# A change to a kernel

A Trainium2 kernel in raw Bass. Each change is traced through the code before it is run; then its result is given, and at the end why.

## The inputs

From the reference program:

~~~python
kernel_name = 'mk_decoder_postln_d2_seqx_r8_4d0361'
~~~

The reference program's inputs, by name, type and shape:

~~~text
x: float32 [4, 256, 128]
ctx_1024: float32 [4, 256, 128]
L0_attn_Wq: float32 [128, 1024]
L0_attn_bq: float32 [1024]
L0_attn_Wk: float32 [128, 1024]
L0_attn_bk: float32 [1024]
L0_attn_Wv: float32 [128, 1024]
L0_attn_bv: float32 [1024]
L0_attn_Wo: float32 [1024, 128]
L0_attn_bo: float32 [128]
L0_xattn_Wq: float32 [128, 1024]
L0_xattn_Wkv: float32 [128, 2048]
L0_xattn_Wo: float32 [1024, 128]
L0_xattn_null_kv: float32 [2, 64]
L0_xattn_q_scale: float32 [64]
L0_xattn_k_scale: float32 [64]
L0_xattn_ln_in_g: float32 [128]
L0_xattn_ln_in_b: float32 [128]
L0_xattn_ln_ctx_g: float32 [128]
L0_xattn_ln_ctx_b: float32 [128]
L0_xattn_ln_out_g: float32 [128]
L0_xattn_ln_out_b: float32 [128]
L0_ffn_ln1_g: float32 [128]
L0_ffn_ln1_b: float32 [128]
L0_ffn_ln2_g: float32 [128]
L0_ffn_ln2_b: float32 [128]
L0_ffn_Wq: float32 [128, 128]
L0_ffn_bq: float32 [128]
L0_ffn_Wk: float32 [128, 128]
L0_ffn_bk: float32 [128]
L0_ffn_Wv: float32 [128, 128]
L0_ffn_bv: float32 [128]
L0_ffn_Wp: float32 [128, 128]
L0_ffn_bp: float32 [128]
L0_ffn_gate_W: float32 [128, 8]
L0_ffn_gate_b: float32 [8]
L0_ffn_exp_W1: float32 [8, 128, 512]
L0_ffn_exp_b1: float32 [8, 512]
L0_ffn_exp_W2: float32 [8, 512, 128]
L0_ffn_exp_b2: float32 [8, 128]
L1_attn_Wq: float32 [128, 128]
L1_attn_bq: float32 [128]
L1_attn_Wk: float32 [128, 128]
L1_attn_bk: float32 [128]
L1_attn_Wv: float32 [128, 128]
L1_attn_bv: float32 [128]
L1_ffn_w1_w: float32 [512, 128]
L1_ffn_w1_s: float32 [512]
L1_ffn_w2_w: float32 [512, 128]
L1_ffn_w2_s: float32 [512]
L1_ffn_h1_w: float32 [512, 512]
L1_ffn_h1_s: float32 [512]
L1_ffn_h2_w: float32 [512, 512]
L1_ffn_h2_s: float32 [512]
L1_ffn_w3_w: float32 [128, 512]
L1_ffn_w3_s: float32 [128]
~~~

## The kernel

This version passes the check below. Parts that the changes do not touch are left out, as marked.

~~~python
from contextlib import ExitStack
import concourse.bass as bass
from concourse import mybir
F32 = mybir.dt.float32
BF16 = mybir.dt.bfloat16
I32 = mybir.dt.int32
U32 = mybir.dt.uint32
ALU = mybir.AluOpType
ACT = mybir.ActivationFunctionType
AX = mybir.AxisListType
B, S, D = 4, 256, 128
P = 128
NC = B * S // P
CB = S // P
H, A = 16, 64
PAIRS = H // 2
HD = D // H
E, FF = 8, 4 * D
# ... lines 19 to 47 left out
    def step(self, ins):
        self.done(ins)
        self.eng.wait_ge(self.sem, self.n)
def decoder(nc, t):
    ctx = ExitStack()
    with ctx:
        def sb(name, shape, dt=F32):
            return ctx.enter_context(nc.sbuf_tensor(name, shape, dt))
        def sem(name):
            return ctx.enter_context(nc.semaphore(name))
        RING = 4
        ring = ctx.enter_context(nc.psum_tensor("ring", [P, RING, 512], F32))
        ptb = ctx.enter_context(nc.psum_tensor("ptb", [P, CB, 512], F32))
        obank = ctx.enter_context(nc.psum_tensor("obank", [P, 512], F32))
        misc = ctx.enter_context(nc.psum_tensor("misc", [P, 512], F32))
# ... lines 63 to 66 left out
        ident = sb("ident", [P, P])
        CONSTS = [-0.5, LN_EPS, float(A) ** 0.5, -float(A) ** 0.5]
        const = sb("const", [P, len(CONSTS), 64])
        C_wq, C_wk, C_wv, C_wp = [sb("C_w" + n, [P, D]) for n in "qkvp"]
        M_gw, M_b2 = sb("M_gw", [P, E]), sb("M_b2", [E, D])
# ... lines 72 to 74 left out
        def col(name, i=0, lo=0, hi=P):
            o = COLS[name][0] + i
            return cols[lo:hi, o:o + 1]
# ... lines 78 to 86 left out
        xn_all = sb("xn_all", [P, NC * P])
        hat = sb("hat", [P, NC, D])
# ... lines 89 to 94 left out
        def take(shape):
            lo, n = taken[0], 1
            for d in shape[1:]:
                n *= d
            taken[0] += n
            assert taken[0] <= ARENA
            names = "abcd"[:len(shape) - 1]
            return arena[0:shape[0], lo:lo + n].rearrange(f"p ({' '.join(names)}) -> p {' '.join(names)}",
                                                          **dict(zip(names, shape[1:])))
# ... lines 104 to 107 left out
        ksq, qsq = take([P, CB * H, A]), take([P, PAIRS, S])
        ktok = [take([P, CB, H * A]) for i in range(2)]
        qT_all = [take([P, PAIRS, S]) for i in range(2)]
        vtok = [take([P, CB, H * A]) for i in range(2)]
# ... lines 112 to 118 stand in the diff
        ssn = take([P, 2, 8 * PAIRS])
        rqt = take([P, 4 * PAIRS])
        negmax, sums, rsum, prq, nrq, snr, mins, pn, pnarg = [take([P, 2, PAIRS, CB, 2]) for i in range(9)]
# ... lines 122 to 128 left out
        loadN = sem("loadN")
# ... lines 130 to 142 left out
        NP = 2 * B * PAIRS
# ... lines 144 to 148 left out
        for bb in range(2 * B):
            s0, b, cross = PAIRS * bb, bb % B, bb >= B
# ... lines 151 to 183 left out
        cst, ring_done, ring_free = sem("cst"), sem("ring_done"), sem("ring_free")
        misc_done, misc_free = sem("misc_done"), sem("misc_free")
        max_ready, norm_done, ssn_ready = sem("max_ready"), sem("norm_done"), sem("ssn_ready")
        load_first, bo_added = sem("load_first"), sem("bo_added")
        pt_done, pt_free, o_done, o_free = sem("pt_done"), sem("pt_free"), sem("o_done"), sem("o_free")
# ... lines 189 to 194 left out
        null_ss, null_pow, null_ready, consts_ready = sem("null_ss"), sem("null_pow"), sem("null_ready"), sem("consts_ready")
        wide_dve, wide_pool = sem("wide_dve"), sem("wide_pool")
        def pool_ln(pool, ch, n, dst, src):
# ... lines 198 to 201 left out
            for c in range(CB):
                ins = nc.gpsimd.tensor_scalar(dst[:, c, :], src[:, c, :], lmv[:, i, c, 0:1], lrs[:, i, c:c + 1], ALU.subtract, ALU.mult)
            return ins
        G = 4
# ... lines 206 to 217 stand in the diff
        qTc, kTc = take([P, 2, S]), take([P, 2, S])
        kzn = take([P, 2, G, S])
        vtn = take([P, 2, CB, H, VW])
        oT4 = [take([P, S]) for i in range(2)]
        pr = take([P, PR, G, SW])
        prT = [take([P, G, CB, S]) for i in range(2)]
        oN, oTn = take([P, 2, CB, D]), take([P, 2, S])
        nmax, nrs = take([P, NGR, 8]), take([P, NGR, 8])
        x1 = take([P, 2, CB, D])
        lmv2, lve2, lrs2 = take([P, B, CB, 2]), take([P, B, CB]), take([P, B, CB])
# ... lines 228 to 237 left out
        wT = take([E, NC * P])
        FIRST = -3
        C_AT = NP + 2
        CSTEPS = NGR + CT + 6
        c_extras = {s: [] for s in range(FIRST, CSTEPS)}
# ... lines 243 to 276 stand in the diff
        steps = []
        for u in range(U):
            steps.append(("mid", u, 0))
            if u:
                steps.append(("out", u - 1, 0))
# ... lines 282 to 286 left out
        before = {e: [] for e in steps + [("end", 0, 0)]}
# ... lines 288 to 346 left out
        with nc.Block() as block:
            @block.sync
            def _(sp):
# ... lines 350 to 368 left out
                for dst, src in [(D_w[:, :], t["D_w"]), (ctxT[:, :, :], t["ctxT"].rearrange("b p s -> p b s")),
                                 (F_w1[:, :], t["F_w1"]), (F_w2[:, :], t["F_w2"]), (F_h1[:, :, :], t["F_h1"]),
                                 (F_h2[:, :, :], t["F_h2"]), (F_w3[:, :, :], t["F_w3"])]:
                    sp.dma_start(dst, src).then_inc(loadF, 16)
# ... lines 373 to 378 left out
            @block.scalar
            def _(act):
                act.dma_start(cols[:, :], t["cols"]).then_inc(loadC, 16)
# ... lines 382 to 389 stand in the diff
                        for r in range(G):
                            if r % 2 == 0:
                                act.wait_ge(c_max, 2 * s + r // 2 + 1)
                            nc.scalar.activation(pr[:, s % PR, r, 0:P], ring[:, r, 0:P], ACT.Exp, bias=nmax[:, s, r:r + 1], scale=-1.0)
                            nc.scalar.activation(pr[:, s % PR, r, P:SW], ring[:, r, P:SW], ACT.Exp, bias=nmax[:, s, G + r:G + r + 1],
                                                 scale=-1.0).then_inc(c_ring_free, 1)
                    if CT <= s < NGR + CT:
                        g = s - CT
                        n = TU * g + 2
                        act.wait_ge(c_pt_done, n + 1)
                        if g >= 2:
                            act.wait_ge(c_o_done, g - 1)
                        nc.scalar.copy(prT[g % 2][:, 2:4, :, P:S].rearrange("p h k q -> p (h k) q"),
                                       ptb[:, n % 2, :].rearrange("p (h q) -> p h q", q=P)).then_inc(c_pt_act, 1)
                    if CT < s <= NGR + CT:
# ... lines 405 to 431 stand in the diff
                        if kind == "gate":
                            act.wait_ge(gap_ready, hf + 1)
                            nc.scalar.activation(e2[:, HT * hf:HT * hf + HT], gap[:, HT * hf:HT * hf + HT], ACT.Exp).then_inc(e2_ready, 1)
                        elif kind == "mix":
                            act.wait_ge(d_arg, hf + 1)
                            t0, t1 = [HB * k * (HB * k + 1) // 2 for k in (hf, hf + 1)]
                            nc.scalar.activation(sc[:, t0:t1, :], sc[:, t0:t1, :], ACT.Exp, scale=float(HD) ** -0.5).then_inc(d_exp, 1)
# ... lines 439 to 457 left out
                    elif kind in ("hid1", "hid2"):
                        n = t_ring_at[kind, u, i]
                        dst, s = (f_b, "F_h1") if kind == "hid1" else (f_a, "F_h2")
                        act.wait_ge(t_ring_done, n + 1)
                        nc.scalar.activation(dst[:, u, i, :], ring[:, n % RING, :], ACT.Gelu, scale=col(s, i)).then_inc(t_ring_free, 1)
                for s in range(STEPS):
# ... lines 464 to 467 left out
                    if TL + 2 <= s < NP + TL + 2:
# ... lines 469 to 471 left out
                        if bb >= 2 and q == 0:
                            act.wait_ge(misc_done, misc_at["out", bb - 2, CB - 1] + 1)
                        if bb < B:
                            nc.scalar.activation(oT[bb % 2][:, q, :], obank[:, 0:S], ACT.Identity, bias=col("A_bv", q)).then_inc(o_free, 1)
                        else:
                            nc.scalar.copy(oT[bb % 2][:, q, :], obank[:, 0:S]).then_inc(o_free, 1)
                    if s < NP:
                        q = s % PAIRS
# ... lines 480 to 493 stand in the diff
                            act.wait_ge(misc_done, misc_at[e] + 1)
                            nc.scalar.copy(pnT[:, :], misc[0:H, 0:S]).then_inc(misc_free, 1)
                    if 1 <= s <= NP:
                        g = s - 1
                        bb, q = g // PAIRS, g % PAIRS
                        i = bb % 2
                        act.wait_ge(max_ready, g + 1)
                        if g >= 4:
# ... lines 502 to 511 stand in the diff
                    for e in ring_extras[s]:
                        kind, b, r = e
                        src = ring[:, ring_at[e] % RING, :]
                        act.wait_ge(ring_done, ring_at[e] + 1)
                        c, hf = r // 2, r % 2
                        if kind == "V":
                            if b >= 2 and r == 0:
                                act.wait_ge(o_done, PAIRS * (b - 1))
                            nc.scalar.copy(vtok[b % 2][:, c, hf * 512:(hf + 1) * 512], src).then_inc(ring_free, 1)
# ... lines 521 to 544 left out
            def _(pe):
                def ring_bank(key):
                    n = ring_at[key]
                    if n >= RING:
                        pe.wait_ge(ring_free, n - RING + 1)
                    return ring[:, n % RING, :]
                def misc_bank(key):
                    if misc_at[key]:
                        pe.wait_ge(misc_free, misc_at[key])
                pe.wait_ge(load_first, 48)
                def t_bank(key):
                    n = t_ring_at[key]
                    if n >= RING:
                        pe.wait_ge(t_ring_free, n - RING + 1)
# ... lines 559 to 564 stand in the diff
                        pe.wait_ge(kz_pool, 2 * b + q // 2 + 1)
                        if s == 0:
                            pe.wait_ge(ring_free, len(ring_at))
                        for c, cols_c in enumerate((slice(0, P), slice(P, SW))):
                            for r in range(G):
                                if s >= 1 and c == 0:
                                    pe.wait_ge(c_ring_free, G * (s - 1) + r + 1)
                                lanes = slice(RG * r, RG * (r + 1))
                                nc.tensor.matmul(ring[:, r, cols_c], qTc[lanes, b % 2, c * P:(c + 1) * P], kzn[lanes, b % 2, q, 0:(c + 1) * P],
                                                 start=c == 0, stop=c == 1, skip_group_check=True)
                        for r in range(G):
# ... lines 576 to 604 stand in the diff
                        pe.wait_ge(c_pt_free, 2 * (g + 1))
                        pe.wait_ge(c_pt_act, g + 1)
# ... lines 607 to 613 stand in the diff
                            for j in range(G):
# ... lines 615 to 652 stand in the diff
                        if f not in x_at:
                            continue
# ... lines 655 to 661 stand in the diff
                            pe.wait_ge(wts_ready, hf + 1)
                            for j in range(HT):
                                ins = nc.tensor.transpose(bank[0:E, j * P:(j + 1) * P], wts[:, HT * hf + j, :], ident[:, :])
# ... lines 665 to 720 left out
                    elif kind in ("hid1", "hid2"):
                        hf = u
                        w, src = (F_h1, f_a) if kind == "hid1" else (F_h2, f_b)
# ... lines 724 to 745 left out
                for s in range(STEPS):
                    if s < NP:
# ... lines 748 to 754 left out
                        if bb < B:
                            xb = xTa[:, bb * S:(bb + 1) * S]
                            nc.tensor.matmul(misc[:, 0:S], A_wq[:, q * P:(q + 1) * P], xb, start=True, stop=True)
                            ins = nc.tensor.matmul(misc[:, S:2 * S], A_wk[:, q * P:(q + 1) * P], xb, start=True, stop=True)
                        else:
                            if q == 0:
                                pe.wait_ge(khat_ready, 4 * (bb - B + 1))
                            for c in range(CB):
                                ins = nc.tensor.transpose(misc[:, c * P:(c + 1) * P], ktok[bb % 2][:, c, q * P:(q + 1) * P], ident[:, :])
                        ins.then_inc(misc_done, 1)
                    if 1 <= s <= NP:
                        g = s - 1
# ... lines 767 to 775 stand in the diff
                            misc_bank(e)
                            pe.wait_ge(pnt_ready, b + 1)
                            for c in range(CB):
                                ins = nc.tensor.transpose(misc[0:H, c * P:(c + 1) * P], pnt[:, c, :], ident[:, :])
                            ins.then_inc(misc_done, 1)
# ... lines 781 to 793 left out
                        elif kind in ("X", "CX"):
                            misc_bank(e)
                            pe.wait_ge(xhat_ready if kind == "X" else c_hat_ready, b + 1)
                            for c in range(CB):
                                ins = nc.tensor.transpose(misc[:, c * P:(c + 1) * P], xhat[:, c, :], ident[:, :])
                            ins.then_inc(misc_done, 1)
                        elif kind == "C":
                            misc_bank(e)
                            pe.wait_ge(chat, 4 * b + 4)
                            for i in range(4):
                                ins = nc.tensor.transpose(misc[:, i * P:(i + 1) * P], hat[:, 4 * b + i, :], ident[:, :])
# ... lines 805 to 811 stand in the diff
                            ins.then_inc(misc_done, 1)
                    if TL <= s < NP + TL:
                        g = s - TL
# ... lines 815 to 817 left out
                        for c in range(CB):
                            if g >= 1:
                                pe.wait_ge(pt_free, CB * (g - 1) + c + 1)
# ... lines 821 to 851 left out
                    for e in ring_extras[s]:
                        kind, b, r = e
                        c, hf = r // 2, r % 2
                        if kind == "V":
                            pe.wait_ge(loadW["A_wv" if b < B else "B_wkv"], 16)
                            j = (b % B) * CB + c
                            src = (xTa if b < B else cn_all)[:, j * P:(j + 1) * P]
# ... lines 859 to 883 left out
                    tail_step(step)
            @block.vector
            def _(dve):
# ... lines 887 to 895 stand in the diff
                lns = [0]
                def ln_begin(src):
                    i = lns[0] % 2
                    for c in range(CB):
                        ins = nc.vector.bn_stats(lst[:, c, :], src[:, c, :])
# ... lines 901 to 905 left out
                c_ch = Chain(dve, c_dve_steps)
# ... lines 907 to 950 left out
                def mix(hf):
                    dve.wait_ge(d_exp, hf + 1)
                    i0, i1 = HB * hf, HB * hf + HB
# ... lines 954 to 972 left out
                    t_ch.step(nc.vector.tensor_tensor(xh, att[:, i0:i1, :].rearrange("p i (c d) -> p (i c) d", c=CB), xh, ALU.add))
                def narrow_step(s):
                    if 0 <= s < NGR:
                        for r in (0, 2):
# ... lines 977 to 1017 stand in the diff
                                                    rowb("C_bp", CB), ALU.add).then_inc(misc_free, 1)
                            dve.wait_ge(misc_free, misc_at[e] + 1)
                            c_ch.step(nc.vector.tensor_tensor(x1[:, b % 2, :, :], y[:, :, :], xb, ALU.add))
                            nc.vector.tensor_tensor(xb, x1[:, b % 2, :, :], xb, ALU.add)
# ... lines 1022 to 1024 left out
                            for c in range(CB):
                                ins = nc.vector.bn_aggr(lmv2[:, b, c, :], st[:, c, :])
                            ins.then_inc(c_var, 1)
                        elif kind == "X2":
                            nc.vector.tensor_scalar(xn_all[:, b * S:(b + 1) * S], misc[:, 0:S], col("C_ln2_g"), col("C_ln2_b"), ALU.mult,
                                                    ALU.add).then_inc(misc_free, 1)
                        elif kind == "GATE":
                            nc.vector.tensor_tensor(logits[:, CB * b:CB * b + CB, :], misc[:, 0:CB * E].rearrange("p (c e) -> p c e", c=CB),
                                                    rowb("M_gb", CB), ALU.add).then_inc(misc_free, 1)
                def tail_step(step):
                    for f in before[step]:
                        kind, hf, i = f
                        xh = x_res[:, HT * hf:HT * hf + HT, :]
                        if f in x_at:
                            if kind == "gate1":
# ... lines 1040 to 1095 left out
                for s in range(STEPS):
# ... lines 1097 to 1105 left out
                    if norm:
# ... lines 1107 to 1109 left out
                        dve.wait_ge(ring_free, ring_at["S", g, CB - 1] + 1)
# ... lines 1111 to 1114 left out
                    if top_:
                        g1 = s - 1
                        b1, q1 = g1 // PAIRS, g1 % PAIRS
                        i1 = b1 % 2
# ... lines 1119 to 1130 stand in the diff
                            reduced = ch.mark(ins)
                    if norm and bb >= B:
                        ch.after(summed)
                        inverted = ch.mark(nc.vector.reciprocal(rsum[:, i, q, :, :], sums[:, i, q, :, :]))
# ... lines 1135 to 1161 left out
                    for e in misc_extras[s]:
# ... lines 1163 to 1174 left out
                        elif kind in ("X", "CX"):
                            gain, bias = ("B_in_g", "B_in_b") if kind == "X" else ("C_ln1_g", "C_ln1_b")
# ... lines 1177 to 1186 left out
                    for e in dve_extras[s]:
                        kind, b = e
                        xb = x_res[:, CB * (b % B):CB * (b % B) + CB, :]
# ... lines 1190 to 1198 left out
                            nc.vector.tensor_scalar(col("C_bq"), col("C_bq"), -float(HD) ** -0.5, None, ALU.mult)
# ... lines 1200 to 1240 left out
            def _(pool):
# ... lines 1242 to 1271 left out
                c_ch = Chain(pool, c_pool_steps)
# ... lines 1273 to 1276 left out
                def narrow_step(s):
                    if s == FIRST:
                        c_ch.step(nc.gpsimd.memset(vtn[:, :, :, :, HD:], 0.0))
                        nc.gpsimd.memset(vtn[:, :, :, :, HD], 1.0).then_inc(c_ones, 1)
                    if -1 <= s < NGR - 1 and (s + 1) % NG == 0:
                        b = (s + 1) // NG
                        pool.wait_ge(misc_free, misc_at["QK", b] + 1)
                        if b >= 2:
                            pool.wait_ge(c_ring_done, G * NG * (b - 1))
# ... lines 1286 to 1292 stand in the diff
                            nc.gpsimd.tensor_tensor(lrs2[:, b, :], lve2[:, b, :], half[:, 0:CB], ALU.pow).then_inc(c_rstd, 1)
                def tail_step(step):
                    for f in before[step]:
# ... lines 1296 to 1300 left out
                for s in range(STEPS):
                    for kind, b, r in misc_extras[s]:
                        if kind == "out" and r == CB - 1:
                            xb = x_res[:, CB * (b % B):CB * (b % B) + CB, :]
# ... lines 1305 to 1312 left out
                    for kind, b in dve_extras[s]:
# ... lines 1314 to 1324 left out
                        if kind in ("xnorm", "cnorm", "norm2"):
                            xb = x_res[:, CB * (b % B):CB * (b % B) + CB, :]
# ... lines 1327 to 1399 left out
~~~

## The check

Each version is built for the chip and then run in the instruction-level simulator with its race detector on. The run must end, and the outputs must be finite and agree with the reference within bounds. A version can fail by a data race, a semaphore race, a deadlock, NaN or inf, wrong values, a read of memory that it has not written, or a refusal by the build. The simulator fills memory that was never written with NaN and refuses most reads of bytes that still belong to an earlier tile.

## Change 1, to the kernel above

~~~diff
--- before.py
+++ after.py
@@ -112,7 +112,7 @@
         B_wo = take([P, PAIRS, D])
         kss, krn = take([P, CB * H]), take([P, CB * H])
         qT = [take([P, S]) for i in range(2)]
-        kz = [take([P, 2, S]) for i in range(2)]
+        kT = [take([P, S]) for i in range(2)]
         probs = [take([P, CB, 2, S]) for i in range(4)]
         probsT = [take([P, 2, CB, S]) for i in range(2)]
         oT = [take([P, PAIRS, S]) for i in range(2)]
@@ -206,12 +206,11 @@
         NG = H // G
         NGR = B * NG
         CT = 1
-        tiles = [(range(0, 4), 0), (range(0, 2), 1), (range(2, 4), 1)]
         PR = 3
         VW = 32
         RG = P // G
         SW = P + S
-        TU = len(tiles)
+        TU = 3
         loadF = sem("loadF")
         loadE = [sem(f"loadE{e}") for e in range(E)]
         taken[0] = 0
@@ -243,34 +242,44 @@
         c_dve = {s: [] for s in range(FIRST, CSTEPS)}
         for b in range(B):
             s0 = NG * b
-            c_extras[s0 - (3 if b < B - 1 else 2)].insert(0, ("QK", b))
-            c_extras[s0 - 1].insert(0, ("V", b))
+            late = int(b < B - 1)
+            c_extras[s0 - 2 - late].append(("QK", b))
+            c_extras[s0 - 2].append(("V", b))
             c_extras[s0 + NG + CT + 2].append(("OT", b))
             c_extras[s0 + NG + CT + 3].append(("OUT", b))
             c_dve[s0 + NG + CT + 4].append(("hat", b))
+        for b in range(B):
             late = int(b < B - 1)
-            c_extras[s0 + NG + CT + 4 + late].append(("X2", b))
-            c_extras[s0 + NG + CT + 5 + late].append(("GATE", b))
-        (c_ring_done, c_ring_free, c_max, c_pt_done, c_pt_free, c_pt_act, c_o_done, c_o_free, c_ot_done, c_ot_free, c_ones, kz_pool,
+            c_extras[NG * b + NG + CT + 4 + late].append(("X2", b))
+            c_extras[NG * b + NG + CT + 5 + late].append(("GATE", b))
+        c_first = {s: [e for e in c_extras[s] if e[0] in ("QK", "V", "OT")] for s in c_extras}
+        c_then = {s: [e for e in c_extras[s] if e[0] in ("OUT", "X2", "GATE")] for s in c_extras}
+        (c_ring_done, c_ring_free, c_max, c_pt_done, c_pt_free, c_pt_act, c_o_done, c_o_free, c_ones, kz_pool,
          c_var, c_rstd, c_xhat, c_dve_steps, c_pool_steps) = map(sem, [
-             "c_ring_done", "c_ring_free", "c_max", "c_pt_done", "c_pt_free", "c_pt_act", "c_o_done", "c_o_free", "c_ot_done", "c_ot_free", "c_ones",
-             "kz_pool", "c_var", "c_rstd", "c_xhat", "c_dve_steps", "c_pool_steps"])
+             "c_ring_done", "c_ring_free", "c_max", "c_pt_done", "c_pt_free", "c_pt_act", "c_o_done", "c_o_free", "c_ones", "kz_pool",
+              "c_var", "c_rstd", "c_xhat", "c_dve_steps", "c_pool_steps"])
         ring_at, misc_at = {}, {}
+        def count_narrow(s):
+            for e in c_first[s]:
+                misc_at[e] = len(misc_at)
+            if 0 <= s - CT - 2 < NGR:
+                misc_at["tr", s - CT - 2] = len(misc_at)
+            for e in c_then[s]:
+                misc_at[e] = len(misc_at)
         for s in range(STEPS):
             if s < NP:
                 misc_at["pair", s] = len(misc_at)
             if 1 <= s <= NP:
-                for c in range(CB):
-                    ring_at["S", s - 1, c] = len(ring_at)
+                for h in range(2):
+                    ring_at["S", s - 1, h] = len(ring_at)
             for e in misc_extras[s]:
                 misc_at[e] = len(misc_at)
             for e in ring_extras[s]:
                 ring_at[e] = len(ring_at)
-            for e in c_extras.get(s - C_AT, []):
-                misc_at[e] = len(misc_at)
+            if s - C_AT >= FIRST:
+                count_narrow(s - C_AT)
         for s in range(STEPS - C_AT, CSTEPS):
-            for e in c_extras[s]:
-                misc_at[e] = len(misc_at)
+            count_narrow(s)
         U = 2 * E
         HT = NC // 2
         HB = B // 2
@@ -382,8 +391,25 @@
                 act.dma_start(A_wk[:, 0:2 * P], t["A_wk"][:, 0:2 * P]).then_inc(load_first, 16)
                 act.wait_ge(cst, 3)
                 nc.scalar.activation(scrap[:, :], const[:, 0, 0:1], ACT.Exp)
-                act.wait_ge(consts_ready, 2)
+                act.wait_ge(consts_ready, 1)
                 def narrow_step(s):
+                    for e in c_first[s]:
+                        kind, b = e
+                        act.wait_ge(misc_done, misc_at[e] + 1)
+                        if kind == "QK":
+                            if b >= 2:
+                                act.wait_ge(kz_pool, 2 * (b - 1))
+                            nc.scalar.activation(kTc[:, b % 2, :], misc[:, S:2 * S], ACT.Identity, bias=col("C_bk"))
+                            ins = nc.scalar.activation(qTc[:, b % 2, :], misc[:, 0:S], ACT.Identity, bias=col("C_bq"),
+                                                       scale=-float(HD) ** -0.5)
+                        elif kind == "V":
+                            act.wait_ge(c_ones, 1)
+                            if b >= 2:
+                                act.wait_ge(c_o_done, NG * (b - 1))
+                            ins = nc.scalar.copy(vtn[:, b % 2, :, :, 0:HD], misc[:, 0:S].rearrange("p (c h d) -> p c h d", c=CB, d=HD))
+                        else:
+                            ins = nc.scalar.activation(oTn[:, b % 2, :], misc[:, 0:S], ACT.Identity, bias=col("C_bv"))
+                        ins.then_inc(misc_free, 1)
                     if 0 <= s < NGR:
                         if s >= PR:
                             act.wait_ge(c_pt_done, TU * (s - PR + 1))
@@ -405,27 +431,8 @@
                         g = s - CT - 1
                         act.wait_ge(c_o_done, g + 1)
                         if g >= 2:
-                            act.wait_ge(c_ot_done, g - 1)
+                            act.wait_ge(misc_done, misc_at["tr", g - 2] + 1)
                         nc.scalar.copy(oT4[g % 2][:, :], obank[:, 0:S]).then_inc(c_o_free, 1)
-                    for e in c_extras[s]:
-                        kind, b = e
-                        if kind in ("QK", "V", "OT"):
-                            act.wait_ge(misc_done, misc_at[e] + 1)
-                        if kind == "QK":
-                            if b >= 2:
-                                act.wait_ge(kz_pool, 2 * (b - 1))
-                            nc.scalar.activation(kTc[:, b % 2, :], misc[:, S:2 * S], ACT.Identity, bias=col("C_bk"))
-                            ins = nc.scalar.activation(qTc[:, b % 2, :], misc[:, 0:S], ACT.Identity, bias=col("C_bq"),
-                                                       scale=-float(HD) ** -0.5)
-                        elif kind == "V":
-                            act.wait_ge(c_ones, 1)
-                            if b >= 2:
-                                act.wait_ge(c_o_done, NG * (b - 1))
-                            ins = nc.scalar.copy(vtn[:, b % 2, :, :, 0:HD], misc[:, 0:S].rearrange("p (c h d) -> p c h d", c=CB, d=HD))
-                        elif kind == "OT":
-                            ins = nc.scalar.activation(oTn[:, b % 2, :], misc[:, 0:S], ACT.Identity, bias=col("C_bv"))
-                        if kind in ("QK", "V", "OT"):
-                            ins.then_inc(misc_free, 1)
                 def tail_step(step):
                     for f in before[step]:
                         kind, hf, i = f
@@ -480,14 +487,11 @@
                         act.wait_ge(misc_done, misc_at["pair", s] + 1)
                         if s >= 2:
                             act.wait_ge(ring_done, ring_at["S", s - 2, 1] + 1)
-                        lo, hi = slice(0, A), slice(A, P)
                         if s < B * PAIRS:
                             nc.scalar.activation(qT[s % 2][:, :], misc[:, 0:S], ACT.Identity, bias=col("A_bq", q), scale=-float(A) ** -0.5)
-                            nc.scalar.activation(kz[s % 2][lo, 0, :], misc[lo, S:2 * S], ACT.Identity, bias=col("A_bk", q, 0, A))
-                            ins = nc.scalar.activation(kz[s % 2][hi, 1, :], misc[hi, S:2 * S], ACT.Identity, bias=col("A_bk", q, A, P))
+                            ins = nc.scalar.activation(kT[s % 2][:, :], misc[:, S:2 * S], ACT.Identity, bias=col("A_bk", q))
                         else:
-                            nc.scalar.copy(kz[s % 2][lo, 0, :], misc[lo, 0:S])
-                            ins = nc.scalar.copy(kz[s % 2][hi, 1, :], misc[hi, 0:S])
+                            ins = nc.scalar.copy(kT[s % 2][:, :], misc[:, 0:S])
                         ins.then_inc(misc_free, 1)
                     for e in misc_extras[s]:
                         if e[0] == "pnT":
@@ -502,10 +506,10 @@
                             act.wait_ge(pt_done, CB * (g - 3))
                         if bb >= B:
                             nc.scalar.activation(pn[:, i, q, :, :], pnarg[:, i, q, :, :], ACT.Exp)
-                        for c in range(CB):
-                            for h in range(2):
+                        for h in range(2):
+                            for c in range(CB):
                                 ins = nc.scalar.activation(
-                                    probs[g % 4][:, c, h, :], ring[:, ring_at["S", g, c] % RING, h * S:(h + 1) * S], ACT.Exp,
+                                    probs[g % 4][:, c, h, :], ring[:, ring_at["S", g, h] % RING, c * S:(c + 1) * S], ACT.Exp,
                                     bias=negmax[:, i, q, c, h:h + 1], scale=-1.0 if bb < B else nrq[:, i, q, c, h:h + 1],
                                     accum_out=sums[:, i, q, c, h:h + 1])
                             ins.then_inc(ring_free, 1)
@@ -559,6 +563,52 @@
                     else:
                         pe.wait_ge(c_ring_free, G * NGR)
                     return ring[:, n % RING, :]
+                def narrow_tiles(g, u):
+                    n = TU * g + u
+                    if u == 0:
+                        pe.wait_ge(c_ring_free, G * (g + 1))
+                    if g == 0 and u < 2:
+                        pe.wait_ge(pt_free, CB * NP)
+                    elif u == 1:
+                        pe.wait_ge(c_pt_act, g)
+                    else:
+                        pe.wait_ge(c_pt_free, 2 * g + u // 2)
+                    for k in range(4):
+                        r, lo = (k, 0) if u == 0 else (2 * (u - 1) + k // 2, P + k % 2 * P)
+                        ins = nc.tensor.transpose(ptb[:, n % 2, k * P:(k + 1) * P], pr[:, g % PR, r, lo:lo + P], ident[:, :])
+                    ins.then_inc(c_pt_done, 1)
+                def narrow_extra(e, s):
+                    kind, b = e
+                    if misc_at[e]:
+                        pe.wait_ge(misc_free, misc_at[e])
+                    xb = xn_all[:, b * S:(b + 1) * S]
+                    if s == FIRST:
+                        pe.wait_ge(loadN, 96)
+                    if kind == "QK":
+                        nc.tensor.matmul(misc[:, 0:S], C_wq[:, :], xb, start=True, stop=True)
+                        ins = nc.tensor.matmul(misc[:, S:2 * S], C_wk[:, :], xb, start=True, stop=True)
+                    for c in range(CB):
+                        xc = xn_all[:, b * S + c * P:b * S + (c + 1) * P]
+                        out = misc[:, c * P:(c + 1) * P]
+                        if kind == "V":
+                            ins = nc.tensor.matmul(out, xc, C_wv[:, :], start=True, stop=True)
+                        elif kind == "OT":
+                            if c == 0:
+                                pe.wait_ge(misc_free, misc_at["tr", NG * (b + 1) - 1] + 1)
+                            ins = nc.tensor.transpose(out, oN[:, b % 2, c, :], ident[:, :])
+                        elif kind == "OUT":
+                            if c == 0:
+                                pe.wait_ge(misc_free, misc_at["OT", b] + 1)
+                            ins = nc.tensor.matmul(out, oTn[:, b % 2, c * P:(c + 1) * P], C_wp[:, :], start=True, stop=True)
+                        elif kind == "X2":
+                            if c == 0:
+                                pe.wait_ge(c_xhat, b + 1)
+                            ins = nc.tensor.transpose(out, hat[:, CB * b + c, :], ident[:, :])
+                        elif kind == "GATE":
+                            if c == 0:
+                                pe.wait_ge(misc_free, misc_at["X2", b] + 1)
+                            ins = nc.tensor.matmul(misc[:, c * E:(c + 1) * E], xc, M_gw[:, :], start=True, stop=True)
+                    ins.then_inc(misc_done, 1)
                 def narrow_step(s):
                     if 0 <= s < NGR:
                         b, q = s // NG, s % NG
@@ -576,29 +626,8 @@
                             nc.tensor.matmul(ring[:, r, :].rearrange("p (x k) -> p x k", k=P)[:, 0:3:2, :], identb[:, :],
                                              causal[:, :].unsqueeze(1).broadcast_to([P, 2, P]), start=False, stop=True,
                                              skip_group_check=True).then_inc(c_ring_done, 1)
-                    for u, (heads, c) in enumerate(tiles):
-                        if CT <= s < NGR + CT:
-                            g = s - CT
-                            n = TU * g + u
-                            if u == 0:
-                                pe.wait_ge(c_ring_free, G * (g + 1))
-                            if g == 0 and u < 2:
-                                pe.wait_ge(pt_free, CB * NP)
-                            elif u == 1:
-                                pe.wait_ge(c_pt_act, g)
-                            else:
-                                pe.wait_ge(c_pt_free, 2 * g + u // 2)
-                            for k in range(4):
-                                r, kc = (k, 0) if c == 0 else (heads[k // 2], k % 2)
-                                lo = c * P + kc * P
-                                ins = nc.tensor.transpose(ptb[:, n % 2, k * P:(k + 1) * P], pr[:, g % PR, r, lo:lo + P], ident[:, :])
-                            ins.then_inc(c_pt_done, 1)
-                        if u == 0 and CT + 1 < s <= NGR + CT + 1:
-                            g = s - CT - 2
-                            pe.wait_ge(c_o_free, g + 1)
-                            for c in range(CB):
-                                ins = nc.tensor.transpose(obank[:, S + c * P:S + (c + 1) * P], oT4[g % 2][:, c * P:(c + 1) * P], ident[:, :])
-                            ins.then_inc(c_ot_done, 1)
+                    for e in c_first[s]:
+                        narrow_extra(e, s)
                     if CT < s <= NGR + CT:
                         g = s - CT - 1
                         b, q = g // NG, g % NG
@@ -607,7 +636,7 @@
                         pe.wait_ge(misc_free, misc_at["V", b] + 1)
                         pe.wait_ge(c_ones, 1)
                         if g >= 1:
-                            pe.wait_ge(c_ot_free, g)
+                            pe.wait_ge(c_o_free, g)
                         else:
                             pe.wait_ge(o_free, NP)
                         for kc in range(CB):
@@ -615,38 +644,20 @@
                                 ins = nc.tensor.matmul(obank[VW * j:VW * j + VW, kc * P:S], vtn[:, b % 2, kc, G * j + q, :],
                                                        prT[g % 2][:, j, kc, kc * P:S], start=kc == 0, stop=True, skip_group_check=True)
                         ins.then_inc(c_o_done, 1)
-                    for e in c_extras[s]:
-                        kind, b = e
-                        if misc_at[e]:
-                            pe.wait_ge(misc_free, misc_at[e])
-                        xb = xn_all[:, b * S:(b + 1) * S]
-                        if s == FIRST:
-                            pe.wait_ge(loadN, 96)
-                        if kind == "QK":
-                            nc.tensor.matmul(misc[:, 0:S], C_wq[:, :], xb, start=True, stop=True)
-                            ins = nc.tensor.matmul(misc[:, S:2 * S], C_wk[:, :], xb, start=True, stop=True)
+                    if 0 <= s - CT - 2 < NGR:
+                        g = s - CT - 2
+                        pe.wait_ge(c_o_free, g + 1)
+                        pe.wait_ge(misc_free, misc_at["tr", g])
                         for c in range(CB):
-                            xc = xn_all[:, b * S + c * P:b * S + (c + 1) * P]
-                            out = misc[:, c * P:(c + 1) * P]
-                            if kind == "V":
-                                ins = nc.tensor.matmul(out, xc, C_wv[:, :], start=True, stop=True)
-                            elif kind == "OT":
-                                if c == 0:
-                                    pe.wait_ge(c_ot_free, NG * (b + 1))
-                                ins = nc.tensor.transpose(out, oN[:, b % 2, c, :], ident[:, :])
-                            elif kind == "OUT":
-                                if c == 0:
-                                    pe.wait_ge(misc_free, misc_at["OT", b] + 1)
-                                ins = nc.tensor.matmul(out, oTn[:, b % 2, c * P:(c + 1) * P], C_wp[:, :], start=True, stop=True)
-                            elif kind == "X2":
-                                if c == 0:
-                                    pe.wait_ge(c_xhat, b + 1)
-                                ins = nc.tensor.transpose(out, hat[:, CB * b + c, :], ident[:, :])
-                            elif kind == "GATE":
-                                if c == 0:
-                                    pe.wait_ge(misc_free, misc_at["X2", b] + 1)
-                                ins = nc.tensor.matmul(misc[:, c * E:(c + 1) * E], xc, M_gw[:, :], start=True, stop=True)
+                            ins = nc.tensor.transpose(misc[:, c * P:(c + 1) * P], oT4[g % 2][:, c * P:(c + 1) * P], ident[:, :])
                         ins.then_inc(misc_done, 1)
+                    if CT <= s < NGR + CT:
+                        narrow_tiles(s - CT, 0)
+                        narrow_tiles(s - CT, 1)
+                    for e in c_then[s]:
+                        narrow_extra(e, s)
+                    if CT <= s < NGR + CT:
+                        narrow_tiles(s - CT, 2)
                 def tail_step(step):
                     for f in before[step]:
                         kind, hf, i = f
@@ -655,7 +666,7 @@
                         if x_at[f] >= 2:
                             pe.wait_ge(x_free, x_at[f] - 1)
                         else:
-                            pe.wait_ge(c_ot_free, NGR)
+                            pe.wait_ge(c_o_free, NGR)
                             pe.wait_ge(misc_free, len(misc_at))
                         bank = xbank(f)
                         if kind == "wT":
@@ -767,9 +778,13 @@
                         bb, q = g // PAIRS, g % PAIRS
                         pe.wait_ge(misc_free, misc_at["pair", g] + 1)
                         qs = qT[g % 2][:, :] if bb < B else qT_all[bb % 2][:, q, :]
+                        banks = [ring_bank(("S", g, h)) for h in range(2)]
                         for c in range(CB):
-                            nc.tensor.matmul(ring_bank(("S", g, c)), qs[:, c * P:(c + 1) * P], kz[g % 2][:, :, :], start=True,
-                                             stop=True).then_inc(ring_done, 1)
+                            for h, rows_h in enumerate((slice(0, A), slice(A, P))):
+                                ins = nc.tensor.matmul(banks[h][:, c * S:(c + 1) * S], qs[rows_h, c * P:(c + 1) * P], kT[g % 2][rows_h, :],
+                                                       start=True, stop=True)
+                                if c == CB - 1:
+                                    ins.then_inc(ring_done, 1)
                     for e in misc_extras[s]:
                         kind, b, r = e
                         if kind == "pnT":
@@ -805,7 +820,7 @@
                             ins.then_inc(misc_done, 1)
                         elif kind == "NV":
                             misc_bank(e)
-                            pe.wait_ge(consts_ready, 3)
+                            pe.wait_ge(consts_ready, 2)
                             pe.wait_ge(loadW["B_wo"], 16)
                             for q in range(PAIRS):
                                 ins = nc.tensor.matmul(misc[0:H, 0:D], nvz[:, q, :], B_wo[:, q, :], start=q == 0, stop=q == PAIRS - 1)
@@ -887,9 +902,6 @@
                 ch = Chain(dve, wide_dve)
                 dve.wait_ge(loadC, 16)
                 nc.vector.tensor_scalar(cols[:, 0:PAIRS], cols[:, 0:PAIRS], -float(A) ** -0.5, None, ALU.mult).then_inc(consts_ready, 1)
-                for i in range(2):
-                    ins = nc.vector.memset(kz[i][:, :, :], 0.0)
-                ins.then_inc(consts_ready, 1)
                 ch.step(nc.vector.memset(blk[:, :], 0.0))
                 nc.vector.memset(blk[0:A, 0:1], 1.0)
                 nc.vector.memset(blk[A:P, 1:2], 1.0)
@@ -977,41 +989,35 @@
                             dve.wait_ge(c_ring_done, G * s + r + 2)
                             nc.vector.tensor_reduce(nmax[:, s, r:r + 2], ring[:, r:r + 2, 0:P], AX.X, ALU.min)
                             nc.vector.tensor_reduce(nmax[:, s, G + r:G + r + 2], ring[:, r:r + 2, P:SW], AX.X, ALU.min).then_inc(c_max, 1)
-                    for u, (heads, c) in enumerate(tiles):
-                        if CT <= s < NGR + CT and u < 2:
-                            g = s - CT
-                            if g >= 2 and u == 0:
-                                dve.wait_ge(c_o_done, g - 1)
+                    if 0 <= s - CT - 2 < NGR:
+                        g = s - CT - 2
+                        b, q = g // NG, g % NG
+                        prod4 = misc[:, 0:S].rearrange("p (c h v) -> p c h v", c=CB, v=VW)
+                        rs = nrs[:, g, :].rearrange("p (c h) -> p c h", c=CB)
+                        dve.wait_ge(misc_done, misc_at["tr", g] + 1)
+                        c_ch.step(nc.vector.reciprocal(rs, prod4[:, :, :, HD]))
+                        if b >= 2 and q == 0:
+                            dve.wait_ge(misc_done, misc_at["OT", b - 2] + 1)
+                        nc.vector.tensor_tensor(oN[:, b % 2, :, :].rearrange("p c (h j d) -> p c h j d", j=G, d=HD)[:, :, :, q, :],
+                                                prod4[:, :, :, 0:HD], rs.unsqueeze(3).broadcast_to([P, CB, G, HD]), ALU.mult)\
+                            .then_inc(misc_free, 1)
+                    if CT <= s < NGR + CT:
+                        g = s - CT
+                        if g >= 2:
+                            dve.wait_ge(c_o_done, g - 1)
+                        for u, dst in enumerate((prT[g % 2][:, :, 0, 0:P], prT[g % 2][:, 0:2, :, P:S].rearrange("p h k q -> p (h k) q"))):
                             n = TU * g + u
                             dve.wait_ge(c_pt_done, n + 1)
-                            src = ptb[:, n % 2, :].rearrange("p (h q) -> p h q", q=P)
-                            if c == 0:
-                                dst = prT[g % 2][:, :, 0, 0:P]
-                            else:
-                                dst = prT[g % 2][:, 0:2, :, P:S].rearrange("p h k q -> p (h k) q")
-                            nc.vector.tensor_copy(dst, src).then_inc(c_pt_free, 1)
-                        if u == 0 and CT + 1 < s <= NGR + CT + 1:
-                            g = s - CT - 2
-                            b, q = g // NG, g % NG
-                            prod4 = obank[:, S:2 * S].rearrange("p (c h v) -> p c h v", c=CB, v=VW)
-                            rs = nrs[:, g, :].rearrange("p (c h) -> p c h", c=CB)
-                            dve.wait_ge(c_ot_done, g + 1)
-                            c_ch.step(nc.vector.reciprocal(rs, prod4[:, :, :, HD]))
-                            if b >= 2 and q == 0:
-                                dve.wait_ge(misc_done, misc_at["OT", b - 2] + 1)
-                            nc.vector.tensor_tensor(oN[:, b % 2, :, :].rearrange("p c (h j d) -> p c h j d", j=G, d=HD)[:, :, :, q, :],
-                                                    prod4[:, :, :, 0:HD], rs.unsqueeze(3).broadcast_to([P, CB, G, HD]), ALU.mult)\
-                                .then_inc(c_ot_free, 1)
+                            nc.vector.tensor_copy(dst, ptb[:, n % 2, :].rearrange("p (h q) -> p h q", q=P)).then_inc(c_pt_free, 1)
                     for kind, b in c_dve[s]:
                         dve.wait_ge(c_rstd, b + 1)
                         for c in range(CB):
                             ins = nc.vector.tensor_scalar(hat[:, CB * b + c, :], x1[:, b % 2, c, :], lmv2[:, b, c, 0:1], lrs2[:, b, c:c + 1],
                                                           ALU.subtract, ALU.mult)
                         ins.then_inc(c_xhat, 1)
-                    for e in c_extras[s]:
+                    for e in c_then[s]:
                         kind, b = e
-                        if kind in ("OUT", "X2", "GATE"):
-                            dve.wait_ge(misc_done, misc_at[e] + 1)
+                        dve.wait_ge(misc_done, misc_at[e] + 1)
                         xb = x_res[:, CB * b:CB * b + CB, :]
                         if kind == "OUT":
                             nc.vector.tensor_tensor(y[:, :, :], misc[:, 0:CB * D].rearrange("p (c d) -> p c d", c=CB),
@@ -1119,12 +1125,13 @@
                         dve.wait_ge(ring_done, ring_at["S", g1, CB - 1] + 1)
                         r = ring_at["S", g1, 0] % RING
                         dst = negmax if b1 < B else mins
-                        if r + CB <= RING:
-                            ins = nc.vector.tensor_reduce(dst[:, i1, q1, :, :], ring[:, r:r + CB, :].rearrange("p c (h k) -> p c h k", h=2), AX.X, ALU.min)
+                        if r + 2 <= RING:
+                            ins = nc.vector.tensor_reduce(dst[:, i1, q1, :, :].rearrange("p c h -> p h c"),
+                                                          ring[:, r:r + 2, :].rearrange("p h (c k) -> p h c k", c=CB), AX.X, ALU.min)
                         else:
-                            for c in range(CB):
-                                r = ring_at["S", g1, c] % RING
-                                ins = nc.vector.tensor_reduce(dst[:, i1, q1, c, :], ring[:, r, :].rearrange("p (h k) -> p h k", h=2), AX.X, ALU.min)
+                            for h in range(2):
+                                r = ring_at["S", g1, h] % RING
+                                ins = nc.vector.tensor_reduce(dst[:, i1, q1, :, h], ring[:, r, :].rearrange("p (c k) -> p c k", c=CB), AX.X, ALU.min)
                         if b1 < B:
                             ins.then_inc(max_ready, 1)
                         else:
@@ -1286,7 +1293,7 @@
                         for j in (0, 2):
                             nc.gpsimd.tensor_tensor(kzn[:, b % 2, j:j + 2, :], kTc[:, b % 2, :].unsqueeze(1).broadcast_to([P, 2, S]),
                                                     gmask[:, j:j + 2].unsqueeze(2).broadcast_to([P, 2, S]), ALU.mult).then_inc(kz_pool, 1)
-                    for kind, b in c_extras[s]:
+                    for kind, b in c_then[s]:
                         if kind == "OUT":
                             pool.wait_ge(c_var, b + 1)
                             c_ch.step(nc.gpsimd.tensor_tensor(lve2[:, b, :], lmv2[:, b, :, 1], const[:, 1, 0:CB], ALU.add))
~~~

### Trace

1. Hunks in order.
 - Arena: `kz` (2 x 512 floats) becomes `kT` (2 x 256).
 - `tiles` is removed and `TU = 3`.
 - Schedule: V(b) moves to s0-2. Lists split into `c_first` and `c_then`; `c_ot_done`/`c_ot_free` go; `("tr", g)` entries join `misc_at`; `ring_at["S", g, h]` is now per head.
 - ACT: `consts_ready` 2 to 1, `c_first` moved to the front, oT4 guard on `misc_done`, `kT` written whole, exp loops h then c.
 - PE: `narrow_tiles` and `narrow_extra`, transposes of oT4 into `misc` instead of `obank`, tail wait on `c_o_free`, half-row score matmuls, NV wait 3 to 2.
 - DVE: kz memset dropped, `tr` reads `misc`, new reduce views. Pool: loop over `c_then`.

2. Half-row scores. For h=0 the operands are `qs[0:64]` and `kT[0:64]`; for h=1 both start at partition 64, so each pair shares a row tile. Contracting 64 rows equals the old 128 rows with zeroed halves. The order is bank h0, h1, h0, h1. Could two row tiles meet in one bank? The Trainium skill's PSUM page warns that this is a collision. Within a pair head 0 writes `banks[0]` and head 1 `banks[1]`, two different banks, and across pairs `ring_bank` waits for the earlier reader of each, so the two row tiles never meet in one unordered. The second `start=True` in a bank clears bits only; c=0 columns are finished and nothing accumulates onto them.

3. Both bank waits now precede the matmuls. For S(g,1) at index n the wait is `ring_free >= n-3`, the release of entry n-4. That entry lies before S(g,0) at n-1, so its release needs nothing the wait delays.

4. ring_done comes on c=1, h=0 then h=1. PE matmuls complete in program order, so `ring_at["S", g1, CB-1] + 1` (h=1) covers all four. ACT's `then_inc(ring_free)` is inside the h loop: two increments per pair, matching two entries.

5. Layout of readers. Bank h holds [c, k]. Exp reads `c * S:(c + 1) * S` of bank h and writes `probs[.., c, h]`, with bias `[c, h]`: consistent. The reduce takes [p,h,c,k] and writes `negmax` viewed p h c, so entry (h,c) lands at [c,h]. In the wrap branch `dst[..., :, h]` gets two values per head. Is there a reader of per-c release among the left-out lines (815-817)? The visible DVE wait uses CB-1, meaning both; the PE lines cannot be judged.

6. kT reuse. At s, ACT waits for `ring_done` of S(s-2,1), the last matmul reading `kT[s%2]`. Both 64-row halves are written by one 128-partition activation, so no unwritten half replaces the dropped memset.

7. consts_ready. The increments were column scale, kz memset, and one more in unprinted lines (NV waited for 3). One is removed and both waits drop by one. Can the unseen increment satisfy ACT's `>= 1`? It had to be ordered after the second for the old wait of 2 to be sound; DVE's first precedes that second. Its line is not printed, so this stays a small risk.

8. Arena shift. Later wide buffers move down 512 floats. Narrow buffers: qTc/kTc 1024, kzn to 3072, vtn 5120, oT4 5632, pr 10240, prT 14336, oN/oTn 15360, nmax/nrs 15616, x1 16128, small ones 16160. Wide `ksq` to `vtok` alone take 4096+12288 = 16384 ahead of `B_wo`. Thus these narrow buffers end below the shifted region. Buffers in lines 228-237 and their load waits are not printed.

9. V(0) moves from narrow step -1 to -2. Its ACT write waits for `c_ones`, which follows Pool's memsets of interleaved bytes of the same vtn at FIRST. The weights are covered by `loadN` 96 at FIRST on the same queue. V(2) at 6 waits `c_o_done >= 4`; PV g=3 ran at PE step 5. V(3) at 10 waits for 8; PV g=7 ran at step 9.

10. Numbering of misc. `count_narrow`: first, tr, then. PE issues `c_first`, PV, tr, tiles 0 and 1, `c_then`, tile 2: the same order. Every misc writer waits `misc_free >= misc_at`, and each entry gets one release (ACT for QK/V/OT, DVE for tr/OUT/X2/GATE). Releases are chained through PE, so no count can be met by the wrong one. tr runs for s = 3..18, g = 0..15, on PE, DVE and in the count alike.

11. Deadlock, middle trip s=10 (QK3, V3, tr g=7, X2 b=0). PE scores need `c_ring_free` from ACT step 9. ACT step 10 starts with QK3 and V3, so it releases misc before waiting on `c_max`. PE PV g=8 needs `c_pt_free` 18 and `c_pt_act` 9, both from step 9. tr g=7 needs `c_o_free` 8, from ACT step 9. DVE takes nmax, then tr, then ptb copies of g=9; PE issues tiles 0 and 1 before X2, so DVE can finish them and reach X2. X2 needs hat b=0, done at DVE step 9. Tile 2 (n=29) needs `c_pt_free` 19, given by DVE's u=0 copy. ACT's prT copy then follows. No cycle.

12. First trips: s=1 has tiles only, with g=0 waiting on `pt_free`; s=2 PV g=0 waits `o_free` NP; s=3 tr g=0 waits `c_o_free` 1. Last: s=18 tr g=15 waits 16, from ACT step 17. OT3 at 19 waits for tr 15; OUT3 20; hat3 and X2 at 21, with DVE doing `c_dve` before `c_then`; GATE at 22, below CSTEPS = 23.

13. Removed `c_ot` waits. obank's only narrow reader is now ACT's oT4 copy, so PV waiting `c_o_free >= g` suffices. oT4 overwrite at g waits `misc_done` of tr g-2. oN is read by OT after `misc_free` of tr 4b+3; its overwrite waits `misc_done` of OT(b-2), issued at step 4b-1 before tr 4b at 4b+3. The tail waits `c_o_free` NGR and `misc_free` `len(misc_at)`, which covers obank and misc. prod4 reads misc[:,0:S], as two 128-column transposes wrote; DVE has one PSUM tensor input.

14. Weighing. No printed line shows a fault. The riskiest new access is PE's oT4 transpose into the shared misc bank, closed by `pe.wait_ge(misc_free, misc_at["tr", g])`; next is the two-row-tile score write, closed by one bank per head within a pair and the `ring_bank` wait across pairs. Remaining doubt lies in unprinted waits on `ring_free`, `consts_ready` and the tail loads. The forecast is a pass.

Verdict before the run: it passes the check (chance of passing: 84 in 100).

### Result

The version passed the check. It also gave the right result on a Trainium2 chip.

## Why change 1 passed

A near version deadlocked:

~~~text
DeadlockException: Deadlock detected!
simulate(): machine quiescent with 28 timeline(s) still parked — deadlock:
  core 0 I-104: parked on SemWait { wait: SyncWait { sync_type: semaphore, id: 174, ant_name: Some("t_hat"), wait_mode: sem_ge_imm, wait_value: Some(26), wait_reg: None }, receive_overhead_ns: 0 }
  core 0 I-1417: parked on SemWait { wait: SyncWait { sync_type: semaphore, id: 168, ant_name: Some("out_done"), wait_mode: sem_ge_imm, wait_value: Some(3), wait_reg: None }, receive_overhead_ns: 4 }
[cut]
~~~

From that version to this one:

~~~diff
--- before.py
+++ after.py
@@ -1010,4 +1010,10 @@
                             dve.wait_ge(c_pt_done, n + 1)
                             nc.vector.tensor_copy(dst, ptb[:, n % 2, :].rearrange("p (h q) -> p h q", q=P)).then_inc(c_pt_free, 1)
+                    for kind, b in c_dve[s]:
+                        dve.wait_ge(c_rstd, b + 1)
+                        for c in range(CB):
+                            ins = nc.vector.tensor_scalar(hat[:, CB * b + c, :], x1[:, b % 2, c, :], lmv2[:, b, c, 0:1], lrs2[:, b, c:c + 1],
+                                                          ALU.subtract, ALU.mult)
+                        ins.then_inc(c_xhat, 1)
                     for e in c_then[s]:
                         kind, b = e
@@ -1032,10 +1038,4 @@
                             nc.vector.tensor_tensor(logits[:, CB * b:CB * b + CB, :], misc[:, 0:CB * E].rearrange("p (c e) -> p c e", c=CB),
                                                     rowb("M_gb", CB), ALU.add).then_inc(misc_free, 1)
-                    for kind, b in c_dve[s]:
-                        dve.wait_ge(c_rstd, b + 1)
-                        for c in range(CB):
-                            ins = nc.vector.tensor_scalar(hat[:, CB * b + c, :], x1[:, b % 2, c, :], lmv2[:, b, c, 0:1], lrs2[:, b, c:c + 1],
-                                                          ALU.subtract, ALU.mult)
-                        ins.then_inc(c_xhat, 1)
                 def tail_step(step):
                     for f in before[step]:
~~~

The tightest place is narrow step 21. There `("hat", 3)` and `("X2", 3)` fall together: hat is scheduled at 4b + 9, and X2 at 4b + 9 + `late`, where `late` is 0 only for b = 3.

On PE, X2(3) waits before its transposes with `pe.wait_ge(c_xhat, b + 1)`, that is 4. DVE's fourth `ins.then_inc(c_xhat, 1)` comes from the `c_dve` loop of the same step. The passing version runs `for kind, b in c_dve[s]:` before `for e in c_then[s]:`, so hat(3) is written before DVE blocks on `misc_done` for X2(3).

The near version has the two loops the other way round. DVE then waits for PE's transpose while PE waits for the hat queued behind that wait. For b = 0, 1 and 2, hat comes one step before X2 (steps 9/10, 13/14 and 17/18), so either order works.

The message reports a quiescent machine and prints only waits on `t_hat` (26) and `out_done` (3). These are likely later work starved by the cycle, since the printed part names neither `c_xhat` nor `misc_done`. The rule comes from the code: an in-order engine must not wait for a result that needs its own later instruction.

The trace in hindsight. The forecast was right. Step 12 decided it: "hat3 and X2 at 21, with DVE doing `c_dve` before `c_then`" is exactly the order that the near version breaks. Step 11 found the one-step gap for b = 0.

One detail in step 12 is false: "s=1 has tiles only". Narrow step 1 also holds the scores of g = 1 and `("QK", 1)`, since 4 - 2 - 1 = 1. The verdict does not rest on it.

Step 7 rested on an unprinted `consts_ready` increment, step 5 left unprinted PE lines open, and step 8 left lines 228-237 unread. The simulator pass settles these doubts for the checker, and the correct chip run shows no harm in that run.

To carry over. When work is split into ordered lists per engine, find the steps where a producer and its consumer share a step, the last batch included. Check there that each engine issues the producer before it waits for the consumer's result.
